# Mamba selective-scan layer followed by a dequantized feed-forward projection

A Trainium2 kernel in Tile, and a series of changes to it. Each change is traced through the code, then its result is given.

The kernel runs a Mamba layer in 512-column chunks, each scanned as two 256-column blocks per group of four channel tiles, and then a feed-forward product; its tile widths go with H = 1024, DIN = 2048, R = 64 and N = 16, so `bcp` holds one buffer per tag for each of the eight state pairs. For every block `prep_group` builds `dt`, `u` and the carried start values `cy`. Each unit then forms `h` on GpSimd, exponentials `da` on ScalarE in PSUM, and a scan on VectorE, after which TensorE transposes accumulate the result over eight units in `py`. The generator `gen_all` supplies projections, output products and the feed-forward work, which `pull` interleaves between units. Semaphores are derived from tile accesses, slots within a tag are taken in code order, and `done_marks` keeps the code from reading a DRAM tile before its writer has been issued.

## The inputs

The reference program's inputs, by name, type and shape:

~~~text
L0_attn_hidden_states: float32 [1, 4096, 1024]
L0_attn_in_proj_w: float32 [1024, 4096]
L0_attn_conv_w: float32 [2048, 4]
L0_attn_conv_b: float32 [2048]
L0_attn_x_proj_w: float32 [96, 2048]
L0_attn_dt_proj_w: float32 [2048, 64]
L0_attn_dt_bias: float32 [2048]
L0_attn_A_log: float32 [2048, 16]
L0_attn_D_param: float32 [2048]
L0_attn_out_proj_w: float32 [1024, 2048]
L0_attn_dt_ln_w: float32 [64]
L0_attn_B_ln_w: float32 [16]
L0_attn_C_ln_w: float32 [16]
L0_ffn_q_scales: float32 [1024, 32]
L0_ffn_q_vals: int32 [1024, 32, 32]
L0_ffn_bias: float32 [1024]
~~~

## The kernel

This version passes the check below.

~~~python
import itertools
import math
from contextlib import ExitStack
from functools import partial
import concourse.bass as bass
import concourse.tile as tile
from concourse import mybir
from concourse.masks import make_identity
from concourse._compat import with_exitstack
F32 = mybir.dt.float32
F32R = mybir.dt.float32r
I32 = mybir.dt.int32
AF = mybir.ActivationFunctionType
ALU = mybir.AluOpType
AX = mybir.AxisListType
PSUM = bass.MemoryType.PSUM
DRAM = bass.MemoryType.DRAM
P = 128
TC = 512
TS = 256
BIG = 1e28
LAG = 32
PREP_N = 2
EPI_N = 0
PRE = 3
X_DELAY = 2
X_DELAY_LAST = 3
R_DELAY = 2
O_LAG = 2
TABLES = "natural_log_exp_and_others"
CAP = 16.0
MM = 213.0
TP = 107.0
@with_exitstack
def mamba_ffn_kernel(ctx, tc, hs, in_w, conv_w, conv_b, xp_w, dt_w, dt_b, a_log, d_par, out_w,
                     dt_ln, b_ln, c_ln, q_scales, q_vals, f_bias, out):
    nc = tc.nc
    _, L, H = hs.shape
    DIN = conv_w.shape[0]
    N = a_log.shape[1]
    R = dt_w.shape[1]
    E = R + 2 * N
    KT = H // P
    ND = DIN // P
    NG = ND // 4
    NHB = H // P
    NTS = TS // P
    sizes = [TC] * (L // TC)
    osizes = [TC] * (L // TC - 1) + [TS] * 2
    starts = [sum(sizes[:i]) for i in range(len(sizes))]
    ostarts = [sum(osizes[:i]) for i in range(len(osizes))]
    NOC = len(osizes)
    NCH = len(sizes)
    hs = hs[0]
    out = out[0]
    def pool(name, bufs, **kw):
        return ctx.enter_context(tc.tile_pool(name=name, bufs=bufs, **kw))
    cst = pool("cst", 1)
    actp = pool("actp", 23)
    wp = pool("wp", 4)
    rows = pool("rows", 4)
    prep = pool("prep", 2)
    smp = pool("smp", 2)
    cio = pool("cio", 4)
    dtp = pool("dtp", 2)
    up = pool("up", 2)
    hp = pool("hp", 6)
    bcp = pool("bcp", 8)
    tmp = pool("tmp", 4)
    ldp = pool("ldp", 2)
    rp = pool("rp", 2)
    ps_a = pool("ps_a", 2, space=PSUM)
    ps_y = pool("ps_y", 1, space=PSUM)
    ps_d = pool("ps_d", 3, space=PSUM)
    dr = pool("dr", 1, space=DRAM)
    def dense(name):
        return ps_d.tile([P, TC], F32, tag="dense", name=name)
    nc.scalar.preload_act_table_set(TABLES)
    ident = cst.tile([P, P], F32, name="ident")
    make_identity(nc, ident)
    mhalf = cst.tile([P, 16], F32, name="mhalf")
    nc.vector.memset(mhalf, -0.5)
    def dtile(name, shape):
        return dr.tile(shape, F32, name=name)
    wi_s = [[dtile(f"wi{m}_{q}", [P, 2, 4, P]) for q in range(2)] for m in range(2 * ND)]
    wo_s = [[[dtile(f"wo{b}_{h}_{q}", [P, 2, 4, P]) for q in range(2)] for h in range(2)] for b in range(NHB)]
    wf_s = [[dtile(f"wf{b}_{q}", [P, 2, 4, P]) for q in range(2)] for b in range(NHB)]
    xp_s = [dtile(f"xp{g}", [P, 4, E]) for g in range(NG)]
    dtw_s = [dtile(f"dtw{g}", [P, 4, 2, P]) for g in range(NG)]
    xc_s = [[dtile(f"xc{c}_{g}", [P, 4, sizes[c]]) for g in range(NG)] for c in range(NCH)]
    sz_s = [[dtile(f"sz{c}_{g}", [P, 4, sizes[c]]) for g in range(NG)] for c in range(NCH)]
    y_s = [[dtile(f"y{c}_{g}", [P, 4, osizes[c]]) for g in range(NG)] for c in range(NOC)]
    b_s = [dtile(f"b{c}", [2 * N, sizes[c]]) for c in range(NCH)]
    b0_s = [[dtile(f"b0{c}_{s}", [N]) for s in range(sizes[c] // TS)] for c in range(NCH)]
    o_s = [[dtile(f"o{c}_{b}", [P, osizes[c]]) for b in range(NHB)] for c in range(NOC)]
    x1b_s = [dtile(f"x1b{c}", [osizes[c], H]) for c in range(NOC)]
    def split(hi, lo, src):
        with tc.high_priority(1000):
            nc.scalar.copy(hi, src)
            nc.vector.tensor_tensor(lo, src, hi.bitcast(F32), ALU.subtract)
    def prep_xp():
        raw = rows.tile([P, 1024], F32, tag="row", name="xraw")
        for k in range(DIN // 1024):
            if k:
                raw = rows.tile([P, 1024], F32, tag="row", name="xraw")
            nc.sync.dma_start(raw[:E], xp_w[:, k * 1024:(k + 1) * 1024])
            for q in range(2):
                ps = dense("xpps")
                for i in range(4):
                    nc.tensor.transpose(ps[:, i * P:i * P + E], raw[:E, (q * 4 + i) * P:(q * 4 + i + 1) * P],
                                        ident[:E, :E])
                xw = cio.tile([P, TC], F32, tag="cio", name="xw")[:, :4 * E].rearrange("p (a b) -> p a b", b=E)
                nc.scalar.copy(xw, ps.rearrange("p (a b) -> p a b", b=P)[:, :, :E])
                nc.sync.dma_start(xp_s[k * 2 + q], xw)
                yield 4 * TP
    def prep_dtw():
        for q in range(ND // 4):
            raw = cio.tile([P, 4, P], F32, tag="cio", name="dtraw")
            src = dt_w[q * 512:(q + 1) * 512].rearrange("(a p) r -> p a r", p=P)
            nc.sync.dma_start(raw[:, :, 0:R], src)
            nc.sync.dma_start(raw[:, :, R:2 * R], src)
            ps = dense("dtps")
            for i in range(4):
                nc.tensor.transpose(ps[:, i * P:(i + 1) * P], raw[:, i, :], ident)
            hi = cio.tile([P, 4, P], F32R, tag="cio", name="dthi")
            lo = cio.tile([P, 4, P], F32R, tag="cio", name="dtlo")
            split(hi, lo, ps.rearrange("p (a b) -> p a b", b=P))
            nc.sync.dma_start(dtw_s[q][:, :, 0, :], hi.bitcast(F32))
            nc.sync.dma_start(dtw_s[q][:, :, 1, :], lo.bitcast(F32))
            yield 4 * TP
    wcount = [0, False]
    def wtile(name):
        wcount[0] += 1
        if wcount[1] and wcount[0] % 2:
            return hp.tile([P, 2, 4, P], F32R, tag="h", name=name)
        return wp.tile([P, 2, 4, P], F32R, tag="w", name=name)
    def prep_out_w():
        for b in range(NHB):
            for h in range(2):
                raw = rows.tile([P, 1024], F32, tag="row", name="oraw")
                nc.sync.dma_start(raw, out_w[b * P:(b + 1) * P, h * 1024:(h + 1) * 1024])
                for q in range(2):
                    w = wtile("owt")
                    ps = dense("ops")
                    for i in range(4):
                        nc.tensor.transpose(ps[:, i * P:(i + 1) * P], raw[:, (q * 4 + i) * P:(q * 4 + i + 1) * P], ident)
                    split(w[:, 0], w[:, 1], ps.rearrange("p (a b) -> p a b", b=P))
                    nc.sync.dma_start(wo_s[b][h][q], w.bitcast(F32))
                yield 8 * TP
    def prep_ffn_w():
        for b in range(NHB):
            qi = rows.tile([P, 1024], I32, tag="row", name="qi")
            nc.sync.dma_start(qi, q_vals[b * P:(b + 1) * P].rearrange("p a b -> p (a b)"))
            sc = smp.tile([P, 32], F32, tag="sc", name="qs")
            nc.sync.dma_start(sc, q_scales[b * P:(b + 1) * P])
            raw = rows.tile([P, 1024], F32, tag="row", name="wraw")
            nc.vector.tensor_scalar(raw, qi, -128.0, None, ALU.add)
            r3 = raw.rearrange("p (a b) -> p a b", b=32)
            nc.vector.tensor_tensor(r3, r3, sc.unsqueeze(2).to_broadcast([P, 32, 32]), ALU.mult)
            for q in range(2):
                w = wtile("fwt")
                ps = dense("fps")
                for i in range(4):
                    nc.tensor.transpose(ps[:, i * P:(i + 1) * P], raw[:, (q * 4 + i) * P:(q * 4 + i + 1) * P], ident)
                split(w[:, 0], w[:, 1], ps.rearrange("p (a b) -> p a b", b=P))
                nc.sync.dma_start(wf_s[b][q], w.bitcast(F32))
            yield 8 * TP
    def normalize(row):
        st = smp.tile([P, 2, 6], F32, tag="st", name="st")
        for k in range(2):
            nc.vector.bn_stats(st[:, k], row[:, k * 512:(k + 1) * 512])
        mv = smp.tile([P, 2], F32, tag="mv", name="mv")
        nc.vector.bn_aggr(mv, st.rearrange("p a b -> p (a b)"))
        rs = smp.tile([P, 1], F32, tag="rs", name="rs")
        nc.gpsimd.tensor_scalar(rs, mv[:, 1:2], 1e-5, None, ALU.add)
        nc.gpsimd.tensor_tensor(rs, rs, mhalf[:, 0:1], ALU.pow)
        nm = smp.tile([P, 1], F32, tag="nm", name="nm")
        nc.gpsimd.tensor_scalar(nm, mv[:, 0:1], rs, -1.0, ALU.mult, ALU.mult)
        nc.scalar.activation(row, row, AF.Identity, scale=rs, bias=nm)
    def norm_transpose(src_rows):
        rw = []
        nt = src_rows.shape[0] // P
        for tb in range(nt):
            if id(src_rows) in last_x:
                row = last_x[id(src_rows)][:, tb, :]
            else:
                row = rows.tile([P, H], F32, tag="row", name="row")
                nc.sync.dma_start(row, src_rows[tb * P:(tb + 1) * P, :])
            normalize(row)
            rw.append(row)
        act = []
        yield act
        for k in range(KT):
            ps = dense("nps")[:, :nt * P]
            for tb in range(nt):
                nc.tensor.transpose(ps[:, tb * P:(tb + 1) * P], rw[tb][:, k * P:(k + 1) * P], ident)
            a = act_pair("nh", nt * P)
            split(a[0], a[1], ps)
            act.append(a)
            yield nt * TP
    norms = {}
    last_y = {}
    last_x = {}
    writes = {}
    norm_it = {}
    def start(kind, c):
        assert kind == "x" or writes[id(x1b_s[c])] == NHB
        src = hs[starts[c]:starts[c] + sizes[c], :] if kind == "x" else x1b_s[c]
        it = norm_transpose(src)
        norms[kind, c] = (next(it), it)
        side.insert(0, [1, itertools.islice(it, PRE)])
    def finish(kind, c):
        if (kind, c) not in norms:
            if kind == "f" and writes.get(id(x1b_s[c]), 0) < NHB:
                yield from flush()
            start(kind, c)
        act, it = norms.pop((kind, c))
        norm_it[id(act)] = it
        return act
    def act_pair(name, sz):
        t = actp.tile([P, TC], F32R, tag="act", name=name)
        if 2 * sz <= TC:
            return t[:, :sz], t[:, sz:2 * sz]
        return t[:, :sz], actp.tile([P, TC], F32R, tag="act", name=name)[:, :sz]
    def side_step():
        while side:
            v = next(side[0][1], None)
            if v is not None:
                yield v
                return
            side.pop(0)
    def drain():
        while side:
            yield from side_step()
    later = []
    side = []
    def flush():
        while later:
            yield later.pop(0)[1]()
    def product(ps, w, act):
        for k in range(KT):
            if k == 4:
                for e in later:
                    e[0] -= 1
                for e in [e for e in later if e[0] <= 0]:
                    later.remove(e)
                    yield e[1]()
            if k == 2 and side:
                for _ in range(side[0][0]):
                    yield from side_step()
            while len(act) < KT:
                yield next(norm_it[id(act)])
            hi, lo = act[k]
            wk = w[k // 4]
            nc.tensor.matmul(ps, wk[:, 0, k % 4, :], hi, start=(k == 0), stop=False)
            nc.tensor.matmul(ps, wk[:, 0, k % 4, :], lo, start=False, stop=False)
            nc.tensor.matmul(ps, wk[:, 1, k % 4, :], hi, start=False, stop=(k == KT - 1))
            yield 3 * MM * hi.shape[-1] / TC
    def load_w(src):
        w = []
        for q in range(2):
            w.append(wtile("wt"))
            nc.sync.dma_start(w[q].bitcast(F32), src[q])
        return w
    def load_wi(c, m):
        if c > 0:
            return load_w(wi_s[m])
        if m < ND:
            raw = hp.tile([P, KT, P], F32, tag="h", name="wiraw")
        else:
            raw = rows.tile([P, KT, P], F32, tag="row", name="wiraw")
        nc.sync.dma_start(raw, in_w[:, m * P:(m + 1) * P].rearrange("(k p) m -> p k m", p=P))
        w = []
        for q in range(2):
            w.append(wtile("wi"))
            split(w[q][:, 0], w[q][:, 1], raw[:, q * 4:q * 4 + 4, :])
            nc.sync.dma_start(wi_s[m][q], w[q].bitcast(F32))
        return w
    def silu(pre):
        s = nc.scalar.activation(pre, pre, AF.Silu)
        p = nc.scalar.preload_act_table_set(TABLES)
        tc.add_manual_dep(p.ins, s.ins.name, mybir.DependencyInfo(mybir.DependencyClass.NoSync,
                          mybir.DependencyReason.DATA), reason="tables follow silu")
    ctx_c = [dict() for _ in range(NCH)]
    done_marks = set()
    def gen_x(c, mixed, nxt=None):
        t0, sz = starts[c], sizes[c]
        nt = sz // P
        act = yield from finish("x", c)
        ctx_c[c]["xn"] = act
        ssm = smp.tile([P, TC // P, E], F32, tag="ssm", name="ssm", bufs=1)[:, :nt]
        corr = smp.tile([P, ND, 3], F32, tag="corr", name="corr")
        part = smp.tile([P, ND, 3], F32, tag="part", name="part")
        nc.gpsimd.tensor_tensor(corr, halo, cw[:, :, 0:1].to_broadcast([P, ND, 3]), ALU.mult)
        for k in (1, 2):
            q = part[:, :, 0:3 - k]
            nc.gpsimd.tensor_tensor(q, halo[:, :, k:3], cw[:, :, k:k + 1].to_broadcast([P, ND, 3 - k]), ALU.mult)
            nc.gpsimd.tensor_tensor(corr[:, :, 0:3 - k], corr[:, :, 0:3 - k], q, ALU.add)
        nx = 2 if mixed else 4
        for p in range(ND // nx):
            if nxt and p == ND // nx - 1 - (PRE + 3) // 4:
                start(*nxt)
            pre = prep.tile([P, 4, TC], F32, tag="pre", name="pre")[:, :, :sz]
            for i in range(4):
                j = i // 2 if mixed else i
                m = p * nx + j
                if mixed and i % 2:
                    yield from z_tile(c, m, act, pre[:, nx + j, :])
                    continue
                w = load_wi(c, m)
                ps = dense("ips")[:, :sz]
                yield from product(ps, w, act)
                with tc.high_priority(1000):
                    t = pre[:, j, :]
                    nc.scalar.activation(t, ps, AF.Identity, scale=cw[:, m, 3:4], bias=cb[:, m:m + 1])
                    for k in (2, 1, 0):
                        o = t[:, 3 - k:]
                        nc.vector.scalar_tensor_tensor(o, ps[:, 0:sz - 3 + k], cw[:, m, k:k + 1], o, ALU.mult, ALU.add)
                    nc.vector.tensor_copy(halo[:, m, :], ps[:, sz - 3:sz])
            nc.gpsimd.tensor_tensor(pre[:, 0:nx, 0:3], pre[:, 0:nx, 0:3], corr[:, p * nx:(p + 1) * nx, :], ALU.add)
            silu(pre)
            g, h = divmod(p * nx, 4)
            nc.sync.dma_start(xc_s[c][g][:, h:h + nx, :], pre[:, 0:nx, :])
            if mixed:
                nc.sync.dma_start(sz_s[c][g][:, h:h + nx, :], pre[:, nx:, :])
                done_marks.add(("z", c, g, h))
            later.append([X_DELAY if p < ND // nx - 1 else X_DELAY_LAST, partial(x_proj, c, p * nx, nx, pre, ssm)])
        later.append([X_DELAY_LAST, partial(rms_norms, c, ssm)])
    def x_proj(c, m, nx, pre, ssm):
        xw = []
        for j in range(0, nx, 2):
            xw.append(smp.tile([P, 2, E], F32, tag="xw", name="xwl"))
            nc.sync.dma_start(xw[-1], xp_s[m // 4][:, (m + j) % 4:(m + j) % 4 + 2])
        nt = sizes[c] // P
        ps = dense("xps")
        for tb in range(nt):
            for j in range(nx):
                nc.tensor.matmul(ps[:, tb * E:(tb + 1) * E], pre[:, j, tb * P:(tb + 1) * P], xw[j // 2][:, j % 2, :],
                                 start=(j == 0), stop=(j == nx - 1))
        v = ps[:, :nt * E].rearrange("p (a b) -> p a b", b=E)
        with tc.high_priority(1000):
            if m == 0:
                nc.vector.tensor_copy(ssm, v)
            else:
                nc.vector.tensor_tensor(ssm, v, ssm, ALU.add)
        return nx * nt * MM
    def rms_norms(c, ssm):
        sz = sizes[c]
        nt = sz // P
        sq = cio.tile([P, TC], F32, tag="cio", name="sq")[:, :nt * E].rearrange("p (a b) -> p a b", b=E)
        nc.scalar.activation(sq, ssm, AF.Square)
        ms = smp.tile([P, 3, TC // P], F32, tag="ms", name="ms")[:, :, :nt]
        for i, (a, b) in enumerate(((0, R), (R, R + N), (R + N, E))):
            nc.vector.tensor_reduce(ms[:, i, :], sq[:, :, a:b], AX.X, ALU.add)
            nc.vector.tensor_scalar(ms[:, i, :], ms[:, i, :], 1.0 / (b - a), 1e-6, ALU.mult, ALU.add)
        nc.gpsimd.tensor_tensor(ms, ms, mhalf[:, 0:3 * nt].rearrange("p (a b) -> p a b", b=nt), ALU.pow)
        nrm = cio.tile([P, TC], F32, tag="cio", name="nrm")[:, :nt * E].rearrange("p (a b) -> p a b", b=E)
        for i, (a, b) in enumerate(((0, R), (R, R + N), (R + N, E))):
            nc.vector.tensor_tensor(nrm[:, :, a:b], ssm[:, :, a:b],
                                    ms[:, i, :].unsqueeze(2).to_broadcast([P, nt, b - a]), ALU.mult)
        lnb_ = lnw.unsqueeze(1)
        dd = cio.tile([P, TC // P, 2 * R], F32, tag="cio", name="dd")[:, :nt]
        for k in range(2):
            nc.vector.tensor_tensor(dd[:, :, k * R:(k + 1) * R], nrm[:, :, 0:R],
                                    lnb_[:, :, 0:R].to_broadcast([P, nt, R]), ALU.mult)
        bc = smp.tile([P, TC // P, 2 * N], F32, tag="bc", name="bc")[:, :nt]
        nc.vector.tensor_tensor(bc, nrm[:, :, R:E], lnb_[:, :, R:E].to_broadcast([P, nt, 2 * N]), ALU.mult)
        for s in range(sz // TS):
            nc.sync.dma_start(b0_s[c][s].rearrange("(a b) -> a b", a=1), bc[0:1, s * NTS, 0:N])
        later.append([R_DELAY if c else 1, partial(rms_transpose, c, dd, bc)])
        return 0.0
    def rms_transpose(c, dd, bc):
        sz = sizes[c]
        nt = sz // P
        ps = dense("rps")[:, :sz]
        for tb in range(nt):
            nc.tensor.transpose(ps[:, tb * P:(tb + 1) * P], dd[:, tb, :], ident)
        hf = cio.tile([P, TC], F32R, tag="cio", name="hf")[:, :sz]
        rr = rp.tile([P, TC], F32R, tag="rr", name="rr")[:, :sz]
        nc.scalar.copy(rr[0:R], ps[0:R])
        nc.scalar.copy(hf[R:2 * R], ps[R:2 * R])
        nc.vector.tensor_tensor(rr[R:2 * R], ps[R:2 * R], hf[R:2 * R].bitcast(F32), ALU.subtract)
        ctx_c[c]["rr"] = rr
        ps = dense("bps")[:, :sz]
        for tb in range(nt):
            nc.tensor.transpose(ps[0:2 * N, tb * P:(tb + 1) * P], bc[:, tb, :], ident)
        bt = cio.tile([2 * N, TC], F32, tag="cio", name="bt")[:, :sz]
        nc.scalar.copy(bt, ps[0:2 * N])
        nc.sync.dma_start(b_s[c], bt)
        done_marks.add(("x", c))
        return 2 * nt * TP
    def gen_z(c):
        act = ctx_c[c].pop("xn")
        sz = sizes[c]
        for g in range(NG):
            pre = prep.tile([P, 4, TC], F32, tag="pre", name="prez")[:, :, :sz]
            for j in range(4):
                yield from z_tile(c, g * 4 + j, act, pre[:, j, :])
            silu(pre)
            nc.sync.dma_start(sz_s[c][g], pre)
            done_marks.add(("z", c, g, 2))
    def z_tile(c, m, act, dst):
        w = load_wi(c, ND + m)
        ps = dense("zps")[:, :sizes[c]]
        yield from product(ps, w, act)
        with tc.high_priority(1000):
            nc.scalar.copy(dst, ps)
    def gen_out(c, half, nxt=None):
        t0, sz = ostarts[c], osizes[c]
        act = []
        for g in (2 * half, 2 * half + 1):
            for j in range(4):
                if (c, g, j) in last_y:
                    act.append(last_y[c, g, j])
                    continue
                hi, lo = act_pair("yh", sz)
                y = lo.bitcast(F32)
                nc.sync.dma_start(y, y_s[c][g][:, j, :])
                with tc.high_priority(1000):
                    nc.scalar.copy(hi, y)
                    nc.gpsimd.tensor_tensor(lo, y, hi.bitcast(F32), ALU.subtract)
                act.append((hi, lo))
        if half and c == NOC - 1:
            last_x[id(x1b_s[c])] = prep.tile([P, 4, TC], F32, tag="pre", name="x1").rearrange(
                "p a b -> p (a b)").rearrange("p (a b) -> p a b", b=H)
        for b in range(NHB):
            if nxt and b == NHB - 1 - PRE:
                start(*nxt)
            w = load_w(wo_s[b][half])
            ev = cio.tile([P, TC], F32, tag="cio", name="ev")[:, :sz]
            if half:
                nc.sync.dma_start(ev, o_s[c][b])
            ps = dense("ops")[:, :sz]
            yield from product(ps, w, act)
            if half == 0:
                with tc.high_priority(1000):
                    nc.scalar.copy(ev, ps)
                nc.sync.dma_start(o_s[c][b], ev)
            else:
                with tc.high_priority(1000):
                    nc.vector.tensor_tensor(ev, ps, ev, ALU.add)
                back(ev, b, hs[t0:t0 + sz, :], x1b_s[c])
    def back(ev, b, src, dst):
        nt = src.shape[0] // P
        xb = cio.tile([P, TC // P, P], F32, tag="cio", name="xb")[:, :nt]
        nc.sync.dma_start(xb, src[:, b * P:(b + 1) * P].rearrange("(a p) h -> p a h", p=P))
        later.append([1, partial(back2, b, ev, xb, dst)])
    def back2(b, ev, xb, dst):
        with tc.high_priority(1000):
            nt = xb.shape[1]
            pt = dense("bkps")[:, :nt * P]
            for tb in range(nt):
                nc.tensor.transpose(pt[:, tb * P:(tb + 1) * P], ev[:, tb * P:(tb + 1) * P], ident)
            x1 = last_x[id(dst)][:, :, b * P:(b + 1) * P] if id(dst) in last_x else xb
            nc.vector.tensor_tensor(x1, pt.rearrange("p (a b) -> p a b", b=P), xb, ALU.add)
        nc.sync.dma_start(dst[:, b * P:(b + 1) * P].rearrange("(a p) h -> p a h", p=P), x1)
        writes[id(dst)] = writes.get(id(dst), 0) + 1
        return nt * TP
    def gen_ffn(c):
        t0, sz = ostarts[c], osizes[c]
        act = yield from finish("f", c)
        for b in range(NHB):
            w = load_w(wf_s[b])
            ps = dense("fps")[:, :sz]
            yield from product(ps, w, act)
            ev = cio.tile([P, TC], F32, tag="cio", name="ev")[:, :sz]
            with tc.high_priority(1000):
                nc.scalar.activation(ev, ps, AF.Identity, bias=fb[:, b:b + 1])
            back(ev, b, x1b_s[c], out[t0:t0 + sz, :])
    def load_bc(c, s, k):
        t = []
        for i, nm in enumerate(("bb", "cc")):
            x = bcp.tile([P, 2, TS], F32, tag=nm, name=nm)
            src = b_s[c][i * N + 2 * k:i * N + 2 * k + 2, s * TS:(s + 1) * TS]
            nc.sync.dma_start(x, src.partition_broadcast(P))
            t.append(x)
        return t
    fgt = dense
    def prep_group(c, s, g):
        rr = ctx_c[c]["rr"][:, s * TS:(s + 1) * TS]
        xl = ldp.tile([P, 4, TS], F32, tag="xl", name="xl", bufs=1)
        nc.sync.dma_start(xl, xc_s[c][g][:, :, s * TS:(s + 1) * TS])
        dt = dtp.tile([P, 4, TS], F32, tag="dt", name="dt")
        if (c, s, g) == (0, 0, 0):
            w0 = hp.tile([P, 4, 2, P], F32R, tag="h", name="dtw0")
            nc.sync.dma_start(w0.bitcast(F32), dtw_s[g])
        for k in range(2):
            ps = fgt("dps")
            for i in range(2):
                j = 2 * k + i
                o = ps[:, i * TS:(i + 1) * TS]
                if (c, s, g) == (0, 0, 0):
                    w = w0[:, j]
                else:
                    w = ldp.tile([P, 2, P], F32R, tag="dtw", name="dtwt", bufs=2)
                    nc.sync.dma_start(w.bitcast(F32), dtw_s[g][:, j])
                nc.tensor.matmul(o, w[:, 0, :], rr, start=True, stop=False)
                nc.tensor.matmul(o, w[0:R, 1, :], rr[0:R], start=False, stop=True)
            r = tmp.tile([P, TC], F32, tag="tmp", name="r")
            for i in range(2):
                d = g * 4 + 2 * k + i
                o = slice(i * TS, (i + 1) * TS)
                nc.scalar.activation(r[:, o], ps[:, o], AF.Relu, scale=-1.0, bias=capd[:, d:d + 1])
            nc.scalar.activation(r, r, AF.Exp, scale=-1.0, bias=capc)
            l = tmp.tile([P, TC], F32, tag="tmp", name="l")
            nc.scalar.activation(l, r, AF.Ln, bias=lnb)
            q = tmp.tile([P, TC], F32, tag="tmp", name="q")
            nc.scalar.activation(q, r, AF.Square, scale=math.sqrt(0.5))
            nc.gpsimd.tensor_tensor(r, r, q, ALU.subtract)
            for i in range(2):
                d = g * 4 + 2 * k + i
                o = slice(i * TS, (i + 1) * TS)
                nc.vector.scalar_tensor_tensor(ps[:, o], ps[:, o], dtb[:, d:d + 1], l[:, o], ALU.add, ALU.max)
            nc.vector.tensor_tensor(dt[:, 2 * k:2 * k + 2, :], ps.rearrange("p (a b) -> p a b", b=TS),
                                    r.rearrange("p (a b) -> p a b", b=TS), ALU.max)
        u = up.tile([P, 4, TS], F32, tag="u", name="u")
        gs = slice(g * 4, g * 4 + 4)
        cy = smp.tile([P, 4, N], F32, tag="cy", name="cy")
        nc.gpsimd.tensor_tensor(cy, amat[:, gs, :], dt[:, :, 0:1].to_broadcast([P, 4, N]), ALU.mult)
        nc.scalar.activation(cy, cy, AF.Exp)
        b0 = smp.tile([P, N], F32, tag="b0", name="b0")
        nc.sync.dma_start(b0, b0_s[c][s].partition_broadcast(P))
        nc.gpsimd.tensor_tensor(u, dt, xl, ALU.mult)
        nc.gpsimd.memset(dt[:, :, 0:1], BIG)
        ub = smp.tile([P, 4, N], F32, tag="ub", name="ub")
        nc.gpsimd.tensor_tensor(ub, u[:, :, 0:1].to_broadcast([P, 4, N]), b0.unsqueeze(1).to_broadcast([P, 4, N]), ALU.mult)
        nc.gpsimd.tensor_tensor(cy, cy, state[:, gs, :], ALU.mult)
        nc.gpsimd.tensor_tensor(cy, cy, ub, ALU.add)
        return dt, u, cy
    def epilogue(c, s, g, hf, yt):
        ts_ = slice(s * TS, (s + 1) * TS)
        j0 = 2 * hf
        xl = ldp.tile([P, 2, TS], F32, tag="xe", name="xe", bufs=2)
        nc.sync.dma_start(xl, xc_s[c][g][:, j0:j0 + 2, ts_])
        zl = ldp.tile([P, 2, TS], F32, tag="xe", name="ze", bufs=2)
        nc.sync.dma_start(zl, sz_s[c][g][:, j0:j0 + 2, ts_])
        ps = dense("yps")
        for j in range(2):
            for tb in range(NTS):
                nc.tensor.transpose(ps[:, j * TS + tb * P:j * TS + (tb + 1) * P], yt[:, tb, j, :], ident)
        for j in range(2):
            d = g * 4 + j0 + j
            o = ps[:, j * TS:(j + 1) * TS]
            nc.vector.scalar_tensor_tensor(xl[:, j, :], xl[:, j, :], dpar[:, d:d + 1], o, ALU.mult, ALU.add)
        nc.gpsimd.tensor_tensor(xl, xl, zl, ALU.mult)
        t = starts[c] + s * TS
        o = max(i for i in range(NOC) if ostarts[i] <= t)
        ts_ = slice(t - ostarts[o], t - ostarts[o] + TS)
        if (c, s, g) == blocks[-1]:
            for j in range(2):
                hi, lo = act_pair("yh", TS)
                nc.scalar.copy(hi, xl[:, j, :])
                nc.vector.tensor_tensor(lo, xl[:, j, :], hi.bitcast(F32), ALU.subtract)
                last_y[o, g, j0 + j] = hi, lo
        else:
            nc.sync.dma_start(y_s[o][g][:, j0:j0 + 2, ts_], xl)
        if ts_.stop == osizes[o] and hf == 1:
            done_marks.add(("y", o, g))
    def unit(c, s, g, hf, k, dt, u, cy, bt, py):
        h = hp.tile([P, 2, 2, TS], F32, tag="h", name="h")
        bb, cc = bt
        js = slice(2 * hf, 2 * hf + 2)
        ns = slice(2 * k, 2 * k + 2)
        with tc.high_priority(10):
            nc.scalar.copy(h[:, :, :, 0], cy[:, js, ns].rearrange("p j n -> p n j"))
        nc.gpsimd.tensor_tensor(h[:, :, :, 1:], u[:, js, 1:].unsqueeze(1).to_broadcast([P, 2, 2, TS - 1]),
                                bb[:, :, 1:].unsqueeze(2).to_broadcast([P, 2, 2, TS - 1]), ALU.mult)
        da = ps_a.tile([P, 2, 2, TS], F32, tag="da", name="da")
        for n in range(2):
            for j in range(2):
                d = g * 4 + 2 * hf + j
                nc.scalar.activation(da[:, n, j, :], dt[:, 2 * hf + j, :], AF.Exp, scale=amat[:, d, 2 * k + n:2 * k + n + 1])
        flat = da.rearrange("p n a b -> p (n a b)")
        hflat = h.rearrange("p n a b -> p (n a b)")
        cb_ = cc.unsqueeze(2).to_broadcast([P, 2, 2, TS])
        if k % 3 == 1:
            nc.vector.tensor_tensor_scan(hflat, flat, hflat, 0.0, ALU.mult, ALU.add)
            last = h[:, :, :, TS - 1]
            hc = hp.tile([P, 2, 2, TS], F32, tag="h", name="hc")
            nc.gpsimd.tensor_tensor(hc, h, cb_, ALU.mult)
        else:
            nc.vector.tensor_tensor_scan(flat, flat, hflat, 0.0, ALU.mult, ALU.add)
            last = da[:, :, :, TS - 1]
            nc.vector.tensor_tensor(h, da, cb_, ALU.mult)
            hc = h
        if not (c == NCH - 1 and s == sizes[c] // TS - 1):
            g0 = g * 4 + 2 * hf
            nc.scalar.copy(state[:, g0:g0 + 2, ns].rearrange("p j n -> p n j"), last)
        for n in range(2):
            for tb in range(NTS):
                for j in range(2):
                    i = tb * 2 + j
                    nc.tensor.matmul(py[:, i * P:(i + 1) * P], hc[:, n, j, tb * P:(tb + 1) * P], ident, is_transpose=True,
                                     start=(k == 0 and n == 0 and i == 0), stop=(k == N // 2 - 1 and n == 1), skip_group_check=True)
    def run_all(g):
        for _ in g:
            pass
    def chain(*gens):
        for g in gens:
            yield from g
    start("x", 0)
    capc = cst.tile([P, 1], F32, name="capc")
    nc.vector.memset(capc, CAP)
    lnb = cst.tile([P, 1], F32, name="lnb")
    nc.vector.memset(lnb, 1.0 - 2.0 ** -22)
    cw = cst.tile([P, ND, 4], F32, name="cw")
    nc.sync.dma_start(cw, conv_w.rearrange("(d p) k -> p d k", p=P))
    cb = cst.tile([P, ND], F32, name="cb")
    nc.sync.dma_start(cb, conv_b.rearrange("(d p) -> p d", p=P))
    dtb = cst.tile([P, ND], F32, name="dtb")
    capd = cst.tile([P, ND], F32, name="capd")
    dpar = cst.tile([P, ND], F32, name="dpar")
    fb = cst.tile([P, NHB], F32, name="fb")
    amat = cst.tile([P, ND, N], F32, name="amat")
    lnw = cst.tile([P, E], F32, name="lnw")
    state = cst.tile([P, ND, N], F32, name="state")
    nc.vector.memset(state, 0.0)
    halo = cst.tile([P, ND, 3], F32, name="halo")
    nc.gpsimd.memset(halo, 0.0)
    def load_consts():
        nc.sync.dma_start(dtb, dt_b.rearrange("(d p) -> p d", p=P))
        nc.vector.tensor_scalar(capd, dtb, -1.0, CAP, ALU.mult, ALU.add)
        nc.sync.dma_start(dpar, d_par.rearrange("(d p) -> p d", p=P))
        nc.sync.dma_start(fb, f_bias.rearrange("(d p) -> p d", p=P))
        nc.sync.dma_start(amat, a_log.rearrange("(d p) n -> p d n", p=P))
        nc.scalar.activation(amat, amat, AF.Exp)
        nc.vector.tensor_scalar(amat, amat, -1.0, -1e-25, ALU.mult, ALU.min)
        nc.sync.dma_start(lnw[:, 0:R], dt_ln.partition_broadcast(P))
        nc.sync.dma_start(lnw[:, R:R + N], b_ln.partition_broadcast(P))
        nc.sync.dma_start(lnw[:, R + N:E], c_ln.partition_broadcast(P))
        yield from prep_xp()
    side.append([1, chain(load_consts(), prep_dtw())])
    run_all(gen_x(0, False))
    def gen_outs(o, nxt=None):
        if o == 0:
            yield from drain()
            side.append([1, prep_ffn_w()])
        for h in range(2):
            yield from wait_mark(("y", o, 2 * h + 1))
            yield from gen_out(o, h, nxt if h == 1 else None)
    def gen_all():
        yield from gen_z(0)
        side.append([1, prep_out_w()])
        o = f = 0
        for c in range(1, NCH):
            yield from gen_x(c, True, ("f", f) if f < o else None)
            while f < o:
                yield from drain()
                yield from gen_ffn(f)
                f += 1
            while ostarts[o] + osizes[o] <= starts[c] - O_LAG * TC:
                yield from gen_outs(o, ("x", c + 1) if o > 0 and c + 1 < NCH else None)
                o += 1
        while o < NOC - 1:
            yield from gen_outs(o, ("f", f) if f < o else None)
            o += 1
            yield from drain()
            if f < NOC - 2:
                yield from gen_ffn(f)
                f += 1
        yield from wait_mark(("y", o, 1))
        yield from gen_out(o, 0, ("f", f))
        while f < NOC - 1:
            yield from drain()
            yield from gen_ffn(f)
            f += 1
        yield from wait_mark(("y", o, 3))
        yield from gen_out(o, 1)
        yield from flush()
        yield from gen_ffn(f)
    def wait_mark(m):
        while m not in done_marks:
            yield 1e9
    blocks = [(c, s, g) for c in range(NCH) for s in range(sizes[c] // TS) for g in range(NG)]
    total = 48 * 4 * TP + (L - osizes[-1]) / TC * (24 * (24 * MM) + 16 * 4 * TP + 32 * TP)
    total += (L - sizes[0]) / TC * (16 * 24 * MM + 40 * TP + 64 * MM) + L / TC * 16 * 24 * MM
    total += 24 * 8 * MM
    bg = gen_all()
    done = 0.0
    over = False
    def pull(target=None, until=None):
        nonlocal done, over
        while not over:
            if until is not None:
                if until in done_marks:
                    return
            elif done >= target:
                return
            try:
                v = next(bg)
                if v >= 1e9:
                    assert until is None
                    return
                done += v
            except StopIteration:
                over = True
    pull(until=("x", 0))
    nxt = prep_group(*blocks[0])
    bts = {}
    for k in range(N // 2):
        bts[0, 0, k] = load_bc(0, 0, k)
    pend = None
    kk = 0
    for i, (c, s, g) in enumerate(blocks):
        dt, u, cy = nxt
        for hf in range(2):
            py = ps_y.tile([P, TC], F32, tag="py", name="py")
            for k in range(N // 2):
                unit(c, s, g, hf, k, dt, u, cy, bts[c, s, k], py)
                if k == EPI_N and pend is not None:
                    pull(until=("z", pend[0], pend[2], 2))
                    with tc.high_priority(1000):
                        epilogue(*pend)
                    pend = None
                kk += 1
                pull(total * max(0, kk - LAG) / (len(blocks) * N - LAG))
                if i + 1 < len(blocks):
                    if hf == 0 and k == PREP_N:
                        if blocks[i + 1][1:] == (0, 0):
                            pull(until=("x", c + 1))
                        with tc.high_priority(1000):
                            nxt = prep_group(*blocks[i + 1])
                    if g == NG - 1 and hf == 1:
                        c2, s2, _ = blocks[i + 1]
                        if c2 != c:
                            pull(until=("x", c2))
                        bts[c2, s2, k] = load_bc(c2, s2, k)
            with tc.high_priority(1000):
                yt = tmp.tile([P, NTS, 2, P], F32, tag="tmp", name="yt")
                nc.scalar.copy(yt.rearrange("p a b c -> p (a b c)"), py)
            pend = (c, s, g, hf, yt)
    pull(1e30)
    with tc.high_priority(1000):
        epilogue(*pend)
    wcount[1] = True
    while not over:
        pull(1e30)
    run_all(flush())
_INS = ['L0_attn_hidden_states', 'L0_attn_in_proj_w', 'L0_attn_conv_w', 'L0_attn_conv_b', 'L0_attn_x_proj_w',
        'L0_attn_dt_proj_w', 'L0_attn_dt_bias', 'L0_attn_A_log', 'L0_attn_D_param', 'L0_attn_out_proj_w',
        'L0_attn_dt_ln_w', 'L0_attn_B_ln_w', 'L0_attn_C_ln_w', 'L0_ffn_q_scales', 'L0_ffn_q_vals', 'L0_ffn_bias']
def kernel(**inputs):
    import numpy as _np
    import concourse.bacc as _bacc
    import concourse.tile as _tile
    from concourse import mybir as _mybir
    from concourse.bass_utils import run_bass_kernel_spmd as _run
    nc = _bacc.Bacc("TRN2", target_bir_lowering=False, num_devices=1)
    arrays, args = {}, []
    for name in _INS:
        a = _np.ascontiguousarray(inputs[name])
        arrays[f"in_{name}_dram"] = a
        args.append(nc.dram_tensor(f"in_{name}_dram", a.shape, _mybir.dt.from_np(a.dtype), kind="ExternalInput").ap())
    shape = inputs[_INS[0]].shape
    args.append(nc.dram_tensor("out_0_dram", shape, _mybir.dt.float32, kind="ExternalOutput").ap())
    with _tile.TileContext(nc, schedule_with_timeline_sim=True) as tc:
        mamba_ffn_kernel(tc, *args)
    r = _run(nc, [arrays], core_ids=[0])
    return r.results[0]["out_0_dram"]
~~~

## The check

Each version is built for the chip and then run in the instruction-level simulator with its race detector on. The run must end, and the outputs must be finite and agree with the reference within bounds. A version can fail by a data race (a PSUM bank conflict among them), a semaphore race, a deadlock, NaN or inf, wrong values, a read of memory that it has not written, or a refusal by the build. The simulator fills memory that was never written with NaN and refuses most reads of bytes that still belong to an earlier tile. Tile gives a tile its slot at its first write; tiles of one tag take their slots in the order in which the code first writes them, while other ready work may be reordered; a deadlock over slots is found when the kernel is built.

## Change 1, to the kernel above

~~~diff
--- before.py
+++ after.py
@@ -27,6 +27,8 @@
 X_DELAY_LAST = 3
 R_DELAY = 2
 O_LAG = 2
+B_AHEAD = 3
+E_AHEAD = 1
 TABLES = "natural_log_exp_and_others"
 CAP = 16.0
 MM = 213.0
@@ -63,8 +65,7 @@
     smp = pool("smp", 2)
     cio = pool("cio", 4)
     dtp = pool("dtp", 2)
-    up = pool("up", 2)
-    hp = pool("hp", 6)
+    hp = pool("hp", 7)
     bcp = pool("bcp", 8)
     tmp = pool("tmp", 4)
     ldp = pool("ldp", 2)
@@ -513,7 +514,7 @@
                 nc.vector.scalar_tensor_tensor(ps[:, o], ps[:, o], dtb[:, d:d + 1], l[:, o], ALU.add, ALU.max)
             nc.vector.tensor_tensor(dt[:, 2 * k:2 * k + 2, :], ps.rearrange("p (a b) -> p a b", b=TS),
                                     r.rearrange("p (a b) -> p a b", b=TS), ALU.max)
-        u = up.tile([P, 4, TS], F32, tag="u", name="u")
+        u = xl
         gs = slice(g * 4, g * 4 + 4)
         cy = smp.tile([P, 4, N], F32, tag="cy", name="cy")
         nc.gpsimd.tensor_tensor(cy, amat[:, gs, :], dt[:, :, 0:1].to_broadcast([P, 4, N]), ALU.mult)
@@ -556,20 +557,27 @@
             nc.sync.dma_start(y_s[o][g][:, j0:j0 + 2, ts_], xl)
         if ts_.stop == osizes[o] and hf == 1:
             done_marks.add(("y", o, g))
-    def unit(c, s, g, hf, k, dt, u, cy, bt, py):
-        h = hp.tile([P, 2, 2, TS], F32, tag="h", name="h")
-        bb, cc = bt
+    def unit_b(v):
+        c, s, g, hf, k = v["at"]
+        dt, u, cy = v["pre"]
+        bb = bts[c, s, k][0]
+        h = v["h"] = hp.tile([P, 2, 2, TS], F32, tag="h", name="h")
         js = slice(2 * hf, 2 * hf + 2)
-        ns = slice(2 * k, 2 * k + 2)
-        with tc.high_priority(10):
-            nc.scalar.copy(h[:, :, :, 0], cy[:, js, ns].rearrange("p j n -> p n j"))
         nc.gpsimd.tensor_tensor(h[:, :, :, 1:], u[:, js, 1:].unsqueeze(1).to_broadcast([P, 2, 2, TS - 1]),
                                 bb[:, :, 1:].unsqueeze(2).to_broadcast([P, 2, 2, TS - 1]), ALU.mult)
-        da = ps_a.tile([P, 2, 2, TS], F32, tag="da", name="da")
+        nc.scalar.copy(h[:, :, :, 0], cy[:, js, 2 * k:2 * k + 2].rearrange("p j n -> p n j"))
+    def unit_e(v):
+        c, s, g, hf, k = v["at"]
+        dt = v["pre"][0]
+        da = v["da"] = ps_a.tile([P, 2, 2, TS], F32, tag="da", name="da")
         for n in range(2):
             for j in range(2):
                 d = g * 4 + 2 * hf + j
                 nc.scalar.activation(da[:, n, j, :], dt[:, 2 * hf + j, :], AF.Exp, scale=amat[:, d, 2 * k + n:2 * k + n + 1])
+    def unit_s(v, py):
+        c, s, g, hf, k = v["at"]
+        cc = bts[c, s, k][1]
+        h, da = v.pop("h"), v.pop("da")
         flat = da.rearrange("p n a b -> p (n a b)")
         hflat = h.rearrange("p n a b -> p (n a b)")
         cb_ = cc.unsqueeze(2).to_broadcast([P, 2, 2, TS])
@@ -585,7 +593,7 @@
             hc = h
         if not (c == NCH - 1 and s == sizes[c] // TS - 1):
             g0 = g * 4 + 2 * hf
-            nc.scalar.copy(state[:, g0:g0 + 2, ns].rearrange("p j n -> p n j"), last)
+            nc.scalar.copy(state[:, g0:g0 + 2, 2 * k:2 * k + 2].rearrange("p j n -> p n j"), last)
         for n in range(2):
             for tb in range(NTS):
                 for j in range(2):
@@ -695,36 +703,45 @@
             except StopIteration:
                 over = True
     pull(until=("x", 0))
-    nxt = prep_group(*blocks[0])
+    pres = {blocks[0]: prep_group(*blocks[0])}
     bts = {}
     for k in range(N // 2):
         bts[0, 0, k] = load_bc(0, 0, k)
+    units = [dict(at=(c, s, g, hf, k)) for c, s, g in blocks for hf in range(2) for k in range(N // 2)]
+    def ahead(i, stage):
+        if i < len(units):
+            units[i]["pre"] = pres[units[i]["at"][:3]]
+            stage(units[i])
+    for i in range(B_AHEAD):
+        ahead(i, unit_b)
+    for i in range(E_AHEAD):
+        ahead(i, unit_e)
     pend = None
-    kk = 0
-    for i, (c, s, g) in enumerate(blocks):
-        dt, u, cy = nxt
-        for hf in range(2):
+    for i, v in enumerate(units):
+        c, s, g, hf, k = v["at"]
+        if k == 0:
             py = ps_y.tile([P, TC], F32, tag="py", name="py")
-            for k in range(N // 2):
-                unit(c, s, g, hf, k, dt, u, cy, bts[c, s, k], py)
-                if k == EPI_N and pend is not None:
-                    pull(until=("z", pend[0], pend[2], 2))
-                    with tc.high_priority(1000):
-                        epilogue(*pend)
-                    pend = None
-                kk += 1
-                pull(total * max(0, kk - LAG) / (len(blocks) * N - LAG))
-                if i + 1 < len(blocks):
-                    if hf == 0 and k == PREP_N:
-                        if blocks[i + 1][1:] == (0, 0):
-                            pull(until=("x", c + 1))
-                        with tc.high_priority(1000):
-                            nxt = prep_group(*blocks[i + 1])
-                    if g == NG - 1 and hf == 1:
-                        c2, s2, _ = blocks[i + 1]
-                        if c2 != c:
-                            pull(until=("x", c2))
-                        bts[c2, s2, k] = load_bc(c2, s2, k)
+        ahead(i + B_AHEAD, unit_b)
+        ahead(i + E_AHEAD, unit_e)
+        unit_s(v, py)
+        v.clear()
+        if k == EPI_N and pend is not None:
+            pull(until=("z", pend[0], pend[2], 2))
+            with tc.high_priority(1000):
+                epilogue(*pend)
+            pend = None
+        pull(total * max(0, i + 1 - LAG) / (len(units) - LAG))
+        b = blocks.index((c, s, g)) + 1
+        if b < len(blocks):
+            if hf == 0 and k == PREP_N:
+                if blocks[b][1:] == (0, 0):
+                    pull(until=("x", c + 1))
+                with tc.high_priority(1000):
+                    pres[blocks[b]] = prep_group(*blocks[b])
+            if g == NG - 1 and hf == 1:
+                c2, s2, _ = blocks[b]
+                bts[c2, s2, k] = load_bc(c2, s2, k)
+        if k == N // 2 - 1:
             with tc.high_priority(1000):
                 yt = tmp.tile([P, NTS, 2, P], F32, tag="tmp", name="yt")
                 nc.scalar.copy(yt.rearrange("p a b c -> p (a b c)"), py)
~~~

The change splits `unit` into `unit_b`, `unit_e` and `unit_s`, issues the first two ahead of the scan, keeps `u` in the `xl` tile, drops pool `up` and gives `hp` seven buffers. Two things are to be checked: whether the next block's `xl` load can wait for every `unit_b` read of `u` without a cycle of waits, and whether each `unit_b` issued ahead finds its `pres` and `bts` entries made.

`xl` has `bufs=1`, and with `u = xl` its readers are the in-place multiply, the `ub` multiply and sixteen `unit_b` calls. `prep_group` for the next block is written after unit 2 of the current one, when `unit_b` has reached unit 5, so its `xl` load waits for the reads of units 6 to 15, which stand later in the code. Those units need the current block's `u`, `cy` and `bb` and a slot of tag `h`. Through the slots of `py` and `yt` they also wait for the next block's `r`, `l` and `q`, tiles of tag `tmp` that depend on nothing that reads `xl`. When `hc` of unit i is written, `h` of units i to i+3 and `hc` hold five of seven slots, and earlier tiles drain without later ones. The wait runs one way, from reads to load.

Unit 0 of the next block reaches `unit_b` in iteration 13 of the current block; `pres` received its entry in iteration 2. `bts[c2, s2, k]` is made in iteration 8+k and first read by `unit_b` in iteration 13+k. For a new chunk, iteration 2 has already pulled to `("x", c + 1)`, behind the write of `b_s`. Units 0 to 2 of the first block find their entries made above the loop.

Verdict: it passes the check.

Result: the version passed the check.

## Change 2, on top of change 1

~~~diff
--- before.py
+++ after.py
@@ -27,7 +27,7 @@
 X_DELAY_LAST = 3
 R_DELAY = 2
 O_LAG = 2
-B_AHEAD = 3
+B_AHEAD = 2
 E_AHEAD = 1
 TABLES = "natural_log_exp_and_others"
 CAP = 16.0
@@ -65,7 +65,8 @@
     smp = pool("smp", 2)
     cio = pool("cio", 4)
     dtp = pool("dtp", 2)
-    hp = pool("hp", 7)
+    up = pool("up", 2)
+    hp = pool("hp", 6)
     bcp = pool("bcp", 8)
     tmp = pool("tmp", 4)
     ldp = pool("ldp", 2)
@@ -514,7 +515,7 @@
                 nc.vector.scalar_tensor_tensor(ps[:, o], ps[:, o], dtb[:, d:d + 1], l[:, o], ALU.add, ALU.max)
             nc.vector.tensor_tensor(dt[:, 2 * k:2 * k + 2, :], ps.rearrange("p (a b) -> p a b", b=TS),
                                     r.rearrange("p (a b) -> p a b", b=TS), ALU.max)
-        u = xl
+        u = up.tile([P, 4, TS], F32, tag="u", name="u")
         gs = slice(g * 4, g * 4 + 4)
         cy = smp.tile([P, 4, N], F32, tag="cy", name="cy")
         nc.gpsimd.tensor_tensor(cy, amat[:, gs, :], dt[:, :, 0:1].to_broadcast([P, 4, N]), ALU.mult)
~~~

The change lowers `B_AHEAD` to 2, returns `hp` to six buffers and gives `u` its own two-buffer pool `up` again. Two things are to be checked: whether six `h` slots serve the tiles written ahead, `hc` and `wiraw` in code order without a cycle of waits, and whether the restored `up` pool fits in SBUF beside the other pools.

Iteration i writes `h` of unit i+2 and then, where `k % 3 == 1`, `hc` of unit i. At that write `h` of units i, i+1 and i+2 plus `hc` hold four of the six slots. Every other tile of the tag belongs to an earlier unit, whose scan, multiply and transposes stand earlier and need no later `h`. The sixteen `wiraw` tiles of the tag belong to `run_all(gen_x(0, False))` and `dtw0` to the first `prep_group`, with their readers, ahead of the first `h`. `wtile` uses the tag only after `wcount[1] = True`, behind the last unit. No wait closes on itself.

In KiB per partition, `actp` takes 46, `wp`, `rows` and `prep` 16 each, `cio`, `dtp`, `up` and `tmp` 8 each, `hp` 24, `bcp` 32, `ldp` 10 and `rp` 4, which is 196. `cst` and `smp` add 3.7 and 6.6 with ND = 16, N = 16 and E = 96. The total of 206.3 lies under the roughly 208 KiB that the Trainium skill, "SBUF — State Buffer", counts as usable.

Verdict: it passes the check.

Result: the version passed the check.

## Change 3, on top of change 1

~~~diff
--- before.py
+++ after.py
@@ -65,6 +65,7 @@
     smp = pool("smp", 2)
     cio = pool("cio", 4)
     dtp = pool("dtp", 2)
+    up = pool("up", 2)
     hp = pool("hp", 7)
     bcp = pool("bcp", 8)
     tmp = pool("tmp", 4)
@@ -514,7 +515,7 @@
                 nc.vector.scalar_tensor_tensor(ps[:, o], ps[:, o], dtb[:, d:d + 1], l[:, o], ALU.add, ALU.max)
             nc.vector.tensor_tensor(dt[:, 2 * k:2 * k + 2, :], ps.rearrange("p (a b) -> p a b", b=TS),
                                     r.rearrange("p (a b) -> p a b", b=TS), ALU.max)
-        u = xl
+        u = up.tile([P, 4, TS], F32, tag="u", name="u")
         gs = slice(g * 4, g * 4 + 4)
         cy = smp.tile([P, 4, N], F32, tag="cy", name="cy")
         nc.gpsimd.tensor_tensor(cy, amat[:, gs, :], dt[:, :, 0:1].to_broadcast([P, 4, N]), ALU.mult)
~~~

The change restores the two-buffer pool `up` and lets `prep_group` write `u` to a tile of it instead of into `xl`, with `hp` kept at seven buffers. Two things are to be checked: whether the single `xl` slot is released by the multiply into `u` before the next block's load, and whether `up` and the seven `h` buffers fit in SBUF together with the other pools.

`xl` keeps `bufs=1` and is written by the load from `xc_s`. Its one reader is now `nc.gpsimd.tensor_tensor(u, dt, xl, ALU.mult)` in the same `prep_group`; `ub` and all `unit_b` calls read the separate tile `u`. That multiply needs `dt`, the load and a slot of `up`. Of the two `up` slots, the one it takes held the block before the current one, whose `unit_b` calls were all issued earlier. So `xl` is released before the next block's load without waiting for anything later.

In KiB per partition, `up` holds two `[P, 4, TS]` buffers, 8, and `hp` seven buffers of 4, 28. With `actp` 46, `wp`, `rows` and `prep` 48 together, `cio`, `dtp` and `tmp` 24, `bcp` 32 and `ldp` 10, the pools ahead of `rp` come to 196. `cst` at 3.7 and `smp` at 6.6, for ND = 16, N = 16 and E = 96, raise this to 206.3 of the roughly 208 usable. `rp` comes last and asks for two buffers of 2 KiB, but less than 2 KiB are left for its 4. The build stops at `rp`.

Verdict: the build refuses it.

Result: the version was refused by the build.

~~~text
ValueError: Not enough space for pool "rp" with 4 kb per partition, max_allocated=0 in MemoryType.SB. There was 1.5625 kb per partition left
  Pool allocated at kernel.py:59
  line 775, in kernel: mamba_ffn_kernel(tc, *args)
~~~

## Change 4, on top of change 1

~~~diff
--- before.py
+++ after.py
@@ -479,7 +479,7 @@
     fgt = dense
     def prep_group(c, s, g):
         rr = ctx_c[c]["rr"][:, s * TS:(s + 1) * TS]
-        xl = ldp.tile([P, 4, TS], F32, tag="xl", name="xl", bufs=1)
+        xl = ldp.tile([P, 4, TS], F32, tag="xl", name="xl", bufs=2)
         nc.sync.dma_start(xl, xc_s[c][g][:, :, s * TS:(s + 1) * TS])
         dt = dtp.tile([P, 4, TS], F32, tag="dt", name="dt")
         if (c, s, g) == (0, 0, 0):
~~~

The change gives the `xl` tag two buffers instead of one, while `u` remains the same tile as `xl`. Two things are to be checked: whether the second `xl` buffer fits in SBUF beside the seven `h` buffers and the other pools, and whether an `xl` slot is refilled only after every `unit_b` that reads its earlier tile as `u`.

`ldp` holds tag `xl` with two buffers of 4 KiB, `xe` with two of 2 KiB and `dtw` with two of 1 KiB, 14 KiB in all. The other pools, in KiB per partition, are `actp` 46, `wp`, `rows` and `prep` 48 together, `cio`, `dtp` and `tmp` 24, `hp` 28, `bcp` 32 and `rp` 4; there is no `up`. That is 196, and `cst` and `smp` add 10.3 at ND = 16, N = 16 and E = 96. The sum of 206.3 stays below the roughly 208 that the Trainium skill, "SBUF — State Buffer", calls usable.

With `u = xl`, the tile's readers are the in-place multiply, `ub` and sixteen `unit_b` calls. `prep_group` for block b+1 runs in iteration 2 of block b and takes the slot of block b-1. The last `unit_b` of block b-1 is issued three units ahead, in iteration 12 of that block, six iterations before. A slot is released only after all accesses of its tile, so the new load follows each of these reads, and each of them stands earlier in the code. Block b's `u` lies in the other slot, untouched.

Verdict: it passes the check.

Result: the version passed the check.

## Change 5, on top of change 4

~~~diff
--- before.py
+++ after.py
@@ -65,6 +65,7 @@
     smp = pool("smp", 2)
     cio = pool("cio", 4)
     dtp = pool("dtp", 2)
+    up = pool("up", 2)
     hp = pool("hp", 7)
     bcp = pool("bcp", 8)
     tmp = pool("tmp", 4)
@@ -514,7 +515,7 @@
                 nc.vector.scalar_tensor_tensor(ps[:, o], ps[:, o], dtb[:, d:d + 1], l[:, o], ALU.add, ALU.max)
             nc.vector.tensor_tensor(dt[:, 2 * k:2 * k + 2, :], ps.rearrange("p (a b) -> p a b", b=TS),
                                     r.rearrange("p (a b) -> p a b", b=TS), ALU.max)
-        u = xl
+        u = up.tile([P, 4, TS], F32, tag="u", name="u")
         gs = slice(g * 4, g * 4 + 4)
         cy = smp.tile([P, 4, N], F32, tag="cy", name="cy")
         nc.gpsimd.tensor_tensor(cy, amat[:, gs, :], dt[:, :, 0:1].to_broadcast([P, 4, N]), ALU.mult)
~~~

The change restores the two-buffer pool `up` and lets `prep_group` write `u` there instead of into `xl`, which keeps two buffers, as `hp` keeps seven. Two things are to be checked: whether every `unit_b` reads its own block's `u` before that slot in `up` is rewritten, and whether `up`, both `xl` buffers, the `h` buffers and the other pools fit in a partition of SBUF.

`u` is written by `nc.gpsimd.tensor_tensor(u, dt, xl, ALU.mult)` into one of two `up` slots. `prep_group` for block b+1 is called in iteration 2 of block b and takes the slot of block b-1. The last `unit_b` of block b-1 is issued three units ahead, in iteration 12 of that block, six iterations earlier. Slot release waits for all accesses of the old tile, so each `unit_b` reads its own block's `u`.

The SBUF pools are declared in the order `cst`, `actp`, `wp`, `rows`, `prep`, `smp`, `cio`, `dtp`, `up`, `hp`, `bcp`, `tmp`, `ldp`, `rp`. Up to `tmp` they take, in KiB per partition, 46 for `actp`, 48 for `wp`, `rows` and `prep`, 32 for `cio`, `dtp`, `up` and `tmp`, 28 for `hp` and 32 for `bcp`, plus 10.3 for `cst` and `smp` at ND = 16, N = 16 and E = 96: 196.3. Of the roughly 208 usable, less than 12 remain. `ldp` needs two `xl` buffers of 4, two `xe` of 2 and two `dtw` of 1, which is 14. The build stops at `ldp`, before `rp` is reached.

Verdict: the build refuses it.

Result: the version was refused by the build.

~~~text
ValueError: Not enough space for pool "ldp" with 14 kb per partition, max_allocated=0 in MemoryType.SB. There was 11.5625 kb per partition left
  Pool allocated at kernel.py:59
  line 775, in kernel: mamba_ffn_kernel(tc, *args)
~~~
